# A change to a kernel

A Trainium2 kernel in raw Bass. Each change is traced through the code before it is run; then its result is given, and at the end why.

## The inputs

From the reference program:

~~~python
kernel_name = 'mk_seq_postln_d1_jaxref_r4_a786d5'
_drawn_inputs = setup_inputs
def setup_inputs(seed: int=0):
    np.random.seed(seed)
    _w = jnp.asarray
    def _L0_attn_setup():
        import jax, jax.numpy as jnp
        import numpy as np
        B, N, E, H = (2, 512, 256, 16)
        D = E // H
        LN_EPS = 1e-05
        key = jax.random.key(seed)
        k1, k2 = jax.random.split(key)
        x = jax.random.normal(k1, (B, N, E), dtype=jnp.float32)
        gamma = jnp.ones((E,), dtype=jnp.float32)
        beta = jnp.zeros((E,), dtype=jnp.float32)
        w_qkv = jax.random.normal(k2, (3 * E, E), dtype=jnp.float32) * E ** (-0.5)
        return {'x': x, 'gamma': gamma, 'beta': beta, 'w_qkv': w_qkv}
    _L0_attn_in = _L0_attn_setup()
    def _L0_ffn_setup():
        import jax, jax.numpy as jnp
        import numpy as np
        D_IN, D_HID = (256, 1024)
        def _ternary(key, shape):
            return jax.random.randint(key, shape, -1, 2).astype(jnp.float32)
        def _tlin(x, w, s):
            return jnp.einsum('bsi,oi->bso', x, w) * s
        key = jax.random.key(seed)
        ks = jax.random.split(key, 12)
        inv = lambda fan: 1.0 / np.sqrt(fan).astype(np.float32)
        return {'x': jax.random.normal(ks[0], (4, 512, D_IN), dtype=jnp.float32), 'w1_w': _ternary(ks[1], (D_HID, D_IN)), 'w1_s': jax.random.uniform(ks[2], (D_HID,), dtype=jnp.float32) * inv(D_IN), 'w2_w': _ternary(ks[3], (D_HID, D_IN)), 'w2_s': jax.random.uniform(ks[4], (D_HID,), dtype=jnp.float32) * inv(D_IN), 'h1_w': _ternary(ks[5], (D_HID, D_HID)), 'h1_s': jax.random.uniform(ks[6], (D_HID,), dtype=jnp.float32) * inv(D_HID), 'h2_w': _ternary(ks[7], (D_HID, D_HID)), 'h2_s': jax.random.uniform(ks[8], (D_HID,), dtype=jnp.float32) * inv(D_HID), 'w3_w': _ternary(ks[9], (D_IN, D_HID)), 'w3_s': jax.random.uniform(ks[10], (D_IN,), dtype=jnp.float32) * inv(D_HID)}
    _L0_ffn_in = _L0_ffn_setup()
    _d = {'L0_attn_x': _L0_attn_in['x'], 'L0_attn_gamma': _L0_attn_in['gamma'], 'L0_attn_beta': _L0_attn_in['beta'], 'L0_attn_w_qkv': _L0_attn_in['w_qkv'], 'L0_ffn_w1_w': _L0_ffn_in['w1_w'], 'L0_ffn_w1_s': _L0_ffn_in['w1_s'], 'L0_ffn_w2_w': _L0_ffn_in['w2_w'], 'L0_ffn_w2_s': _L0_ffn_in['w2_s'], 'L0_ffn_h1_w': _L0_ffn_in['h1_w'], 'L0_ffn_h1_s': _L0_ffn_in['h1_s'], 'L0_ffn_h2_w': _L0_ffn_in['h2_w'], 'L0_ffn_h2_s': _L0_ffn_in['h2_s'], 'L0_ffn_w3_w': _L0_ffn_in['w3_w'], 'L0_ffn_w3_s': _L0_ffn_in['w3_s']}
    _x0 = _d['L0_attn_x']
    _d['L0_attn_x'] = jax.random.normal(jax.random.fold_in(jax.random.key(seed), 1), (1, 4096, 256), dtype=_x0.dtype)
    del _x0
    return _d
def setup_inputs(seed=0):
    import zlib
    import numpy as np
    out = dict(_drawn_inputs(seed))
    spreads = {'L0_attn_gamma': (1.0, 0.2), 'L0_attn_beta': (0.0, 0.1)}
    factors = {'L0_ffn_w1_w': 8.0,
     'L0_ffn_w1_s': 8.0,
     'L0_ffn_w2_w': 8.0,
     'L0_ffn_w2_s': 8.0,
     'L0_ffn_h1_w': 8.0,
     'L0_ffn_h1_s': 8.0,
     'L0_ffn_h2_w': 8.0,
     'L0_ffn_h2_s': 8.0,
     'L0_ffn_w3_w': 8.0,
     'L0_ffn_w3_s': 8.0}
    for name, (base, spread) in spreads.items():
        noise = np.random.default_rng([zlib.crc32(name.encode()), seed]).standard_normal(out[name].shape)
        drawn = base * np.exp(spread * noise) if base else spread * noise
        out[name] = jnp.asarray(drawn.astype(out[name].dtype))
    for name, factor in factors.items():
        out[name] = (out[name] * factor).astype(out[name].dtype)
    return out
~~~

## The kernel

This version passes the check below. Parts that the changes do not touch are left out, as marked.

~~~python
import concourse.bass as bass
from concourse import mybir
from contextlib import ExitStack
fp32 = mybir.dt.float32
fp32r = mybir.dt.float32r
bf16 = mybir.dt.bfloat16
int32 = mybir.dt.int32
ALU = mybir.AluOpType
ACT = mybir.ActivationFunctionType
AX = mybir.AxisListType
S, E, H, FF = 4096, 256, 16, 1024
D = E // H
P = 128
EC, FC = E // P, FF // P
QB = 512
NJ = S // QB
TI = QB // P
G, GH = 4, 4
GE = GH * D
# ... lines 20 to 24 left out
ROWS = 4 * D
MROW = P - 2
NST, NMX, NPB = 3, 3, 2
AV_AFTER = 2
NQ = 4
def tiles_of(j):
    return TI * (j + 1)
TBASE = [sum(tiles_of(i) for i in range(j)) for j in range(NJ + 1)]
NT = TBASE[NJ]
def max_unit(j, n):
    h, rest = divmod(n, TI * (j + 1))
    i, c = divmod(rest, j + 1)
    return h, i, c, QB if c < j else P * (i + 1)
NEXT = NJ
def units_of(J):
    return GH * TI * (J % NJ + 1)
class Plan:
    def __init__(self, steps, preps, maxima):
        self.steps, self.preps, self.maxima = steps, preps, maxima
        self.base = {J: sum(units_of(i) for i in maxima if i < J) for J in maxima}
        ahead = [(J, n) for J in maxima for n in range(units_of(J))]
        self.work, at = {}, 0
# ... lines 47 to 49 left out
        for j in steps:
            T = tiles_of(j)
            goal = min(len(ahead), sum(1 for J, _ in ahead if J <= j + 1) + LEAD[j])
            first = NEXT_MAX_AT if j == NJ - 1 else 0
            begin, stop = at, T - STOP[j]
            for t in range(T):
# ... lines 56 to 62 left out
                for J, where in preps.items():
# ... lines 64 to 68 left out
        self.misc = [(kind, J) for J in preps if not preps[J] for kind in ("qk", "v")]
        if not steps:
            self.misc += [("max", J) for J in maxima]
        for _, passes in self.work.values():
            self.misc += passes
        if steps:
            self.misc.append(("acc", NJ - 1))
    def prep_count(self, J):
        return 1 + list(self.preps).index(J)
    def max_count(self, J):
        return 1 + self.maxima.index(J)
ACC_AT = 1
LEAD = [20, 10, 8, 8, 8, 8, 0, GH * TI * 3]
STOP = [0, 0, 0, 0, 0, 0, 3, 0]
NEXT_MAX_AT = 11
WITHIN = {J: (J - 3, 2) for J in range(3, NJ)}
START = Plan([], {NEXT: None, NEXT + 1: None, NEXT + 2: None}, [NEXT, NEXT + 1])
GROUP = Plan(range(NJ), {**WITHIN, NEXT: (NJ - 1, 5), NEXT + 1: (NJ - 1, 9), NEXT + 2: (NJ - 1, 13)},
             list(range(2, NEXT + 2)))
LAST = Plan(range(NJ), WITHIN, list(range(2, NJ)))
def block_kernel(nc, x, gamma, beta, wqkv, w1, s1, w2, s2, h1w, h1s, h2w, h2s, w3, s3, out):
    with ExitStack() as ctx:
        def sb(name, shape, dt=fp32):
            return ctx.enter_context(nc.sbuf_tensor(name, shape, dt))
# ... lines 93 to 97 left out
        with ExitStack() as own:
            def sba(name, shape, dt=fp32):
                return own.enter_context(nc.sbuf_tensor(name, shape, dt))
            xnT = sba("xnT", [P, EC, S])
            KS = sba("KS", [P, GH, S], fp32r)
            QS = sba("QS", [P, NQ, GH, QB], fp32r)
            V = sba("V", [P, S // P, GH, VW])
# ... lines 105 to 107 left out
            normalise(nc, x, gamma, beta, xres, ident, eps, xnT, KS, QS, V, qscale, mask, ident16, banks)
            attend(nc, wqkv, xres, ident, xnT, KS, QS, V, qscale, mask, ident16, banks,
# ... lines 110 to 121 left out
def normalise(nc, x, gamma, beta, xres, ident, eps, xnT, KS, QS, V, qscale, mask, ident16, banks):
    with ExitStack() as ctx:
        def sem(name):
            return ctx.enter_context(nc.semaphore(name))
        def sb(name, shape, dt=fp32):
            return ctx.enter_context(nc.sbuf_tensor(name, shape, dt))
# ... lines 128 to 134 left out
        x_load = [sem(f"x_load{c}") for c in range(NJ)]
# ... lines 136 to 144 left out
        block = ctx.enter_context(nc.Block())
        @block.sync
        def _(sp):
            sp.dma_start(gb[:, 0, :], gamma).then_inc(const_load, 16)
            sp.dma_start(gb[:, 1, :], beta).then_inc(const_load, 16)
            for c in range(NJ):
                sp.dma_start(xres[:, TI * c:TI * (c + 1), :],
                             x[0, QB * c:QB * (c + 1), :].rearrange("(t p) e -> p t e", p=P)).then_inc(x_load[c], 16)
        @block.gpsimd
        def _(pool):
            pool.memset(ident[:, :], 0.0).then_inc(zeroed, 1)
            pool.memset(mask[:, :], 0.0).then_inc(zeroed, 1)
            pool.memset(eps[:, :], EPS).then_inc(consts, 1)
            pool.memset(qscale[:, :], float(D) ** -0.5).then_inc(zeroed, 1)
            pool.wait_ge(zeroed, 3)
            pool.affine_select(out=ident[:, :], in_=ident[:, :], compare_op=ALU.not_equal, fill=1.0, base=0,
                               pattern=[[-1, P]], channel_multiplier=1).then_inc(consts, 1)
            pool.affine_select(out=mask[:, :], in_=mask[:, :], compare_op=ALU.is_ge, fill=MASK, base=0,
                               pattern=[[-1, P]], channel_multiplier=1).then_inc(consts, 1)
            pool.affine_select(out=qscale[:, :], in_=qscale[:, :], compare_op=ALU.is_gt, fill=1.0, base=GE,
                               pattern=[[0, 1]], channel_multiplier=-1).then_inc(consts, 1)
            pool.memset(V[:, :, :, :], 0.0).then_inc(zeroed, 1)
            pool.wait_ge(zeroed, 4)
            pool.memset(V[:, :, :, D:D + 1], 1.0).then_inc(consts, 1)
            pool.wait_ge(consts, 5)
            pool.memset(KS[ROWS:P, :, :].bitcast(fp32), 0.0).then_inc(zeroed, 1)
            pool.wait_ge(zeroed, 5)
            pool.memset(QS[ROWS:P, :, :, :].bitcast(fp32), 0.0).then_inc(zeroed, 1)
            pool.wait_ge(zeroed, 6)
            low = KS[P - 32:P, :, :]
            pool.affine_select(out=low, in_=low.bitcast(fp32), compare_op=ALU.is_gt, fill=1.0, base=MROW - (P - 32),
                               pattern=[[0, GH], [0, S]], channel_multiplier=-1).then_inc(consts, 1)
        @block.scalar
        def _(act):
            act.wait_ge(const_load, 32)
            def deviation(c):
                act.wait_ge(stat_done, 2 * TI * (c + 1))
                act.activation(std[:, :, :], mv[:, :, 1:2], ACT.Sqrt, bias=eps[:, :]).then_inc(std_done, 1)
            act.wait_ge(consts, 1)
            deviation(0)
            for c in range(NJ):
                if c < NJ - 1:
                    deviation(c + 1)
                for f in range(EC):
                    act.wait_ge(xnt_ready, EC * c + f + 1)
                    act.activation(xnT[:, f, QB * c:QB * (c + 1)], banks[(EC * c + f) % 4][:, :], ACT.Identity,
                                   scale=gb[:, 0, f:f + 1], bias=gb[:, 1, f:f + 1]).then_inc(xnt_done, 1)
        @block.vector
        def _(dve):
            for c in range(NJ):
                base = 2 * TI * c
                dve.wait_ge(x_load[c], 16)
                for i in range(TI):
                    dve.bn_stats(stats[:, i, :], xres[:, TI * c + i, :]).then_inc(stat_done, 1)
                dve.wait_ge(stat_done, base + TI)
                for i in range(TI):
                    dve.bn_aggr(mv[:, i, :], stats[:, i, :]).then_inc(stat_done, 1)
                dve.wait_ge(std_done, c + 1)
                dve.reciprocal(rstd[:, :, :], std[:, :, :]).then_inc(rstd_done, 1)
                dve.wait_ge(rstd_done, c + 1)
                if c >= 2:
                    dve.wait_ge(xnt_ready, EC * (c - 1))
                for i in range(TI):
                    dve.tensor_scalar(xn[:, c % 2, i, :], xres[:, TI * c + i, :], mv[:, i, 0:1], rstd[:, i, :],
                                      ALU.subtract, ALU.mult).then_inc(xn_done, 1)
            dve.wait_ge(consts, 2)
            dve.tensor_copy(ident16[:, :], ident[:, :]).then_inc(cast_done, 1)
        @block.tensor
        def _(pe):
            pe.wait_ge(consts, 2)
            for c in range(NJ):
                pe.wait_ge(xn_done, TI * (c + 1))
                for f in range(EC):
                    n = EC * c + f
                    if n >= 4:
                        pe.wait_ge(xnt_done, n - 3)
                    for i in range(TI):
                        last = pe.transpose(banks[n % 4][:, P * i:P * (i + 1)],
                                            xn[:, c % 2, i, P * f:P * (f + 1)], ident[:, :])
                    last.then_inc(xnt_ready, 1)
def attend(nc, wqkv, xres, ident, xnT, KS, QS, V, qscale, mask, ident16, banks, ff_weights, low_bits):
    with ExitStack() as ctx:
        sems = []
        def sem(name):
            sems.append(ctx.enter_context(nc.semaphore(name)))
            return sems[-1]
        def sb(name, shape, dt=fp32):
            return ctx.enter_context(nc.sbuf_tensor(name, shape, dt))
        PR = sb("PR", [P, NPB, GH, QB])
        wg = sb("wg", [P, EC, 3 * GE])
        qk_hi = sb("qk_hi", [P, QB], fp32r)
        qk_lo = sb("qk_lo", [P, QB], fp32r)
        acc_sb = sb("acc_sb", [P, QB])
        pm = sb("pm", [P, GH * TI, NJ])
        rowmax = sb("rowmax", [P, GH * TI])
        mneg = sb("mneg", [P, 2, GH * TI], fp32r)
        mrow = sb("mrow", [2 * GH * TI, P], fp32r)
        recip = sb("recip", [P, TI, GH, 1])
        attn = sb("attn", [P, TI, GH, D])
        low_row = sb("low_row", [1, P])
        low_part = sb("low_part", [P, 1])
        low_max = sb("low_max", [P, 1], int32)
        chunks = [xnT[:, 0, WC * slot:WC * (slot + 1)].bitcast(int32) for slot in range(2)]
        ored = xnT[:, 1, 0:WC].bitcast(int32)
        ST, MX, ACC, MISC = banks[0:NST], banks[NST:NST + NMX], banks[6], banks[7]
        wg_load = sem("wg_load")
        qk_ready = sem("qk_ready")
# ... lines 252 to 257 stand in the diff
        mx_done = sem("mx_done")
        rowmax_done = sem("rowmax_done")
        mneg_hi = sem("mneg_hi")
        mneg_done = sem("mneg_done")
        mt_ready = sem("mt_ready")
        mrow_done = sem("mrow_done")
        max_stacked = sem("max_stacked")
        st_ready = sem("st_ready")
        exp_done = sem("exp_done")
        av_done = sem("av_done")
        acc_done = sem("acc_done")
        at_ready = sem("at_ready")
        recip_done = sem("recip_done")
        attn_done = sem("attn_done")
        res_done = sem("res_done")
        first_chunk = sem("first_chunk")
        chunk_load = [sem(f"chunk_load{i}") for i in range(2)]
        or_done = sem("or_done")
        row_load = sem("row_load")
        def st_count(j, t, h):
            return GH * (TBASE[j] + t) + h + 1
        before_last = GH * TBASE[NJ - 1]
        ST_LAST = [ST[(before_last + s) % NST] for s in range(NST)] + [MX[0]]
        def st_bank(j, t, h):
            n = st_count(j, t, h) - 1
            return ST_LAST[(n - before_last) % len(ST_LAST)] if j == NJ - 1 else ST[n % NST]
        def mx_bank(plan, J, n):
            v = plan.base[J] + n
            return MX[1 + v % (NMX - 1)] if plan.steps and J >= NEXT else MX[v % NMX]
        def tile_count(j, t):
            return TBASE[j] + t + 1
        def weight_chunks():
            for w in ff_weights:
                r = WC // w.shape[1]
                for at in range(0, w.shape[0], P * r):
                    yield w[at:at + P * r, :].rearrange("(p r) f -> p (r f)", r=r).bitcast(int32)
        n_chunks = len(list(weight_chunks()))
        def program(g, plan):
            block = ctx_g.enter_context(nc.Block())
            @block.sync
            def _(sp):
                def load_weights():
                    if NJ - 1 in plan.preps:
# ... lines 301 to 341 stand in the diff
                        if n == 0:
                            sp.dma_start(ored, chunk).then_inc(first_chunk, 16)
                            continue
                        if n >= 3:
                            sp.wait_ge(or_done, n - 2)
                        sp.dma_start(chunks[n % 2], chunk).then_inc(chunk_load[n % 2], 16)
                    sp.wait_ge(or_done, n_chunks + 2)
# ... lines 349 to 363 stand in the diff
                    act.wait_ge(v_ready, count)
                    act.activation(V[:, TI * j:TI * (j + 1), :, 0:D],
                                   MISC[:, 0:TI * GE].rearrange("p (i h d) -> p i h d", i=TI, h=GH),
                                   ACT.Copy).then_inc(v_done, 1)
                def copy_max(J):
                    count = plan.max_count(J)
                    act.wait_ge(mt_ready, count)
# ... lines 371 to 376 stand in the diff
                        act.wait_ge(at_ready, j)
                    act.activation(acc_sb[:, :], ACC[:, :], ACT.Copy).then_inc(acc_done, 1)
                if not plan.steps:
                    for J in plan.preps:
                        high_part(J)
                        copy_v(J)
                    for J in plan.maxima:
                        copy_max(J)
                for j in plan.steps:
                    for t in range(tiles_of(j)):
                        off = max(0, P * (t - TI * j))
                        for h in range(GH):
                            act.wait_ge(st_ready, st_count(j, t, h))
                            if h == 0 and tile_count(j, t) > NPB:
                                act.wait_ge(av_done, tile_count(j, t) - NPB)
                            act.activation(PR[:, t % NPB, h, off:QB], st_bank(j, t, h)[:, off:QB], ACT.Exp)\
                               .then_inc(exp_done, 1)
                        if t == 0 and j > 0:
                            copy_acc(j - 1)
                        for kind, J in plan.work[j, t][1]:
                            if kind != "acc":
                                {"qk": high_part, "v": copy_v, "max": copy_max}[kind](J)
                if plan.steps:
                    copy_acc(NJ - 1)
            @block.vector
            def _(dve):
                def split(J):
# ... lines 404 to 410 stand in the diff
                def maximum(J, n):
                    h, i, c, width = max_unit(J % NJ, n)
                    v = plan.base[J] + n
                    dve.wait_ge(mx_ready, v + 1)
                    dve.reduce_max(pm[:, h * TI + i, c:c + 1], mx_bank(plan, J, n)[:, 0:width], AX.X)\
                       .then_inc(mx_done, 1)
                def row_maximum(J):
                    j, count = J % NJ, plan.max_count(J)
                    dve.wait_ge(mx_done, plan.base[J] + units_of(J))
                    dve.tensor_reduce(rowmax[:, :], pm[:, :, 0:j + 1], axis=AX.X, op=ALU.max).then_inc(rowmax_done, 1)
                    dve.wait_ge(rowmax_done, count)
                    if count > 1:
                        dve.wait_ge(mt_ready, count - 1)
                    dve.tensor_scalar(mneg[:, 0, :], rowmax[:, :], -1.0, None, ALU.mult).then_inc(mneg_hi, 1)
                    dve.wait_ge(mneg_hi, count)
                    dve.scalar_tensor_tensor(out=mneg[:, 1, :], in0=rowmax[:, :], scalar=-1.0,
                                             in1=mneg[:, 0, :].bitcast(fp32), op0=ALU.mult, op1=ALU.subtract)\
                       .then_inc(mneg_done, 1)
                def attention_out(j):
                    dve.wait_ge(at_ready, j + 1)
                    sums = MISC[:, :].rearrange("p (i h w) -> p i h w", i=TI, h=GH)
                    dve.reciprocal(recip[:, :, :, :], sums[:, :, :, D:D + 1]).then_inc(recip_done, 1)
                    dve.wait_ge(recip_done, j + 1)
                    dve.tensor_tensor(attn[:, :, :, :], sums[:, :, :, 0:D],
                                      recip[:, :, :, :].broadcast_to([P, TI, GH, D]), ALU.mult).then_inc(attn_done, 1)
                    dve.wait_ge(attn_done, j + 1)
                    own = xres[:, TI * j:TI * (j + 1), bass.ds(g * GE, GE)]
# ... lines 438 to 455 left out
                if not plan.steps:
                    for J in plan.preps:
# ... lines 458 to 462 left out
                for j in plan.steps:
                    for t in range(tiles_of(j)):
# ... lines 465 to 469 left out
                        for kind, J in passes:
                            if kind == "acc":
                                attention_out(J)
                            if kind == "qk":
# ... lines 474 to 476 left out
                if plan.steps:
                    attention_out(NJ - 1)
            @block.tensor
            def _(pe):
                def misc_free(kind, j):
                    at = plan.misc.index((kind, j))
                    if at == 0:
                        return
                    kind, j = plan.misc[at - 1]
                    if kind == "qk":
                        pe.wait_ge(lo_done, plan.prep_count(j))
                    if kind == "v":
                        pe.wait_ge(v_done, plan.prep_count(j))
                    if kind == "max":
                        pe.wait_ge(mrow_done, plan.max_count(j))
                    if kind == "acc":
                        pe.wait_ge(attn_done, j + 1)
                def project_qk(J):
                    j = J % NJ
                    if J == NEXT:
                        pe.wait_ge(wg_load, 16)
                    misc_free("qk", J)
                    for c in range(EC):
                        last = pe.matmul(MISC[:, :], wg[:, c, 0:2 * GE], xnT[:, c, QB * j:QB * (j + 1)],
                                         start=(c == 0), stop=(c == EC - 1))
                    last.then_inc(qk_ready, 1)
                def project_v(J):
                    j = J % NJ
                    misc_free("v", J)
                    for i in range(TI):
                        at = QB * j + P * i
                        for c in range(EC):
                            last = pe.matmul(MISC[:, GE * i:GE * (i + 1)], xnT[:, c, at:at + P],
                                             wg[:, c, 2 * GE:3 * GE], start=(c == 0), stop=(c == EC - 1))
                    last.then_inc(v_ready, 1)
                def maximum(J, n):
                    j = J % NJ
# ... lines 514 to 520 stand in the diff
                        pe.wait_ge(mx_done, v - NMX + 1)
                    diagonal = c == j
                    bank = mx_bank(plan, J, n)
                    last = pe.matmul(bank[:, 0:width], QS[0:MROW, j % NQ, h, P * i:P * (i + 1)],
                                     KS[0:MROW, h, QB * c:QB * c + width], start=True, stop=not diagonal)
                    if diagonal:
                        last = pe.matmul(bank[:, width - P:width], ident16[:, :], mask[:, :],
                                         start=False, stop=True)
                    last.then_inc(mx_ready, 1)
                def transpose_max(J):
                    misc_free("max", J)
                    pe.wait_ge(mneg_done, plan.max_count(J))
                    pe.transpose(MISC[0:2 * GH * TI, 0:P], mneg[:, :, :].rearrange("p a n -> p (a n)").bitcast(fp32),
                                 ident[:, :]).then_inc(mt_ready, 1)
                def score(j, t, h):
                    off = max(0, P * (t - TI * j))
                    if t == 0 and h == 0 and j in plan.maxima:
                        pe.wait_ge(max_stacked, 32 * plan.max_count(j))
                    count = st_count(j, t, h)
                    if count == before_last + NST + 1:
                        pe.wait_ge(mx_done, plan.base[NJ - 1] + units_of(NJ - 1))
                    elif count > before_last + NST:
                        pe.wait_ge(exp_done, count - NST - 1)
                    elif count > NST:
                        pe.wait_ge(exp_done, count - NST)
                    diagonal = t >= TI * j
                    last = pe.matmul(st_bank(j, t, h)[:, off:QB], KS[:, h, P * t:P * (t + 1)],
                                     QS[:, j % NQ, h, off:QB], start=True, stop=not diagonal)
# ... lines 549 to 552 left out
                def product(j, t):
                    off = max(0, P * (t - TI * j))
                    if t == 0:
                        if j >= 1:
                            pe.wait_ge(acc_done, j)
                        if j in plan.preps:
                            pe.wait_ge(v_done, plan.prep_count(j))
                    pe.wait_ge(exp_done, st_count(j, t, GH - 1))
                    for h in range(GH):
                        last = pe.matmul(ACC[VW * h:VW * (h + 1), off:QB], V[:, t, h, :], PR[:, t % NPB, h, off:QB],
# ... lines 563 to 570 left out
                if not plan.steps:
                    for J in plan.preps:
# ... lines 573 to 579 left out
                for j in plan.steps:
                    for t in range(tiles_of(j)):
                        units, passes = plan.work[j, t]
                        for h in range(GH):
                            score(j, t, h)
                            for J, n in units[len(units) * h // GH:len(units) * (h + 1) // GH]:
# ... lines 586 to 589 left out
                        for kind, J in passes:
                            {"qk": project_qk, "v": project_v, "max": transpose_max, "acc": transpose_acc}[kind](J)
                if plan.steps:
                    product(*last_tile)
                    transpose_acc(NJ - 1)
# ... lines 595 to 603 left out
def feed_forward_exact(nc, w1, s1, w2, s2, h1w, h1s, h2w, h2s, w3, s3, out, xres, ident, eps, banks):
    with ExitStack() as ctx:
        sems = []
        def sem(name, kept=False):
            s = ctx.enter_context(nc.semaphore("e_" + name))
            if not kept:
                sems.append(s)
            return s
        def sb(name, shape, dt=fp32):
            return ctx.enter_context(nc.sbuf_tensor("e_" + name, shape, dt))
# ... lines 614 to 626 left out
        x1T = sb("x1T", [P, 2, EC, QB], fp32r)
        hid = sb("hid", [P, 2, 2, FC, QB], fp32r)
        tmp = sb("tmp", [P, NTMP, QB])
# ... lines 630 to 653 left out
        hi_done = sem("hi_done")
# ... lines 655 to 664 left out
        def program(b):
            block = ctx_b.enter_context(nc.Block())
            @block.sync
            def _(sp):
                for T in range(NB):
                    sp.wait_ge(o_done, T + 1)
                    sp.dma_start(out_v[bass.ds(NB * b + T, 1), :, :, :].rearrange("o p t e -> p (o t) e"),
                                 y[:, :, :]).then_inc(stored, 16)
                sp.wait_ge(stored, 16 * NB)
            @block.gpsimd
            def _(pool):
                pool.wait_ge(stored, 16 * NB)
            @block.scalar
            def _(act):
                def std_x1(T):
                    act.wait_ge(x1_stat, NS * (T + 1))
                    act.activation(std[:, :, :], mv[:, :, 1:2], ACT.Sqrt, bias=eps[:, :]).then_inc(x1_std, 1)
                def std_y(T):
                    act.wait_ge(y_stat, NY * (T + 1))
                    act.activation(ystd[:, :, :], ymv[:, :, 1:2], ACT.Sqrt, bias=eps[:, :]).then_inc(y_std, 1)
                def copy_x1T(T):
                    for f in range(EC):
                        act.wait_ge(x1t_ready, EC * T + f + 1)
                        act.activation(x1T[:, 0, f, :], TB[f][:, :], ACT.Copy).then_inc(x1t_hi, 1)
                def gated_hi(T, o):
                    act.wait_ge(glu_done, FC * T + o + 1)
                    act.activation(hid[:, T % 2, 0, o, :], tmp[:, unit(T, o) % NTMP, :], ACT.Copy).then_inc(hi_done, 1)
                def tmp_free(u):
                    if u >= NTMP:
                        act.wait_ge(parts_done, u - NTMP + 1)
                std_x1(0)
                copy_x1T(0)
                for T in range(NB):
                    for o in range(FC):
                        act.wait_ge(glu_ready, FC * T + o + 1)
                        tmp_free(unit(T, o))
                        act.activation(tmp[:, unit(T, o) % NTMP, :], RING[2 * (o % 3)][:, :], ACT.Silu,
                                       scale=s_sb[:, 0, o:o + 1]).then_inc(silu_done, 1)
                        if o > 0:
                            gated_hi(T, o - 1)
                    gated_hi(T, FC - 1)
                    for n in range(2 * FC):
                        u = unit(T, FC + n)
                        act.wait_ge(hid_ready, 2 * FC * T + n + 1)
                        tmp_free(u)
                        act.activation(tmp[:, u % NTMP, :], RING[(4 + n) % NR][:, :], ACT.Gelu,
                                       scale=s_sb[:, 2 + n // FC, n % FC:n % FC + 1]).then_inc(gelu_done, 1)
                        if n == 4:
                            if T > 0:
                                std_y(T - 1)
                            if T < NB - 1:
                                std_x1(T + 1)
                    if T < NB - 1:
                        copy_x1T(T + 1)
                std_y(NB - 1)
            @block.vector
            def _(dve):
# ... lines 722 to 748 left out
                def low_part(u, buffer, c):
                    dve.wait_ge(hi_done, u + 1)
# ... lines 751 to 780 left out
                for T in range(NB):
# ... lines 782 to 794 left out
                    for n in range(2 * FC):
# ... lines 796 to 798 left out
                        dve.tensor_copy(hid[:, buffer, 0, n % FC, :], tmp[:, u % NTMP, :]).then_inc(hi_done, 1)
# ... lines 800 to 811 left out
            @block.tensor
            def _(pe):
# ... lines 814 to 820 left out
                for T in range(NB):
                    for o in range(FC):
# ... lines 823 to 826 left out
                        for w, at in ((w1_sb, 0), (w2_sb, 1)):
                            for c in range(EC):
                                if o == 0 and at == 0:
                                    pe.wait_ge(x1t_lo, EC * T + c + 1)
                                for part in range(2):
                                    last = pe.matmul(RING[2 * (o % 3) + at][:, :], w[:, c, P * o:P * (o + 1)],
                                                     x1T[:, part, c, :], start=(c == 0 and part == 0),
                                                     stop=(c == EC - 1 and part == 1))
                        last.then_inc(glu_ready, 1)
                    for n in range(2 * FC):
# ... lines 837 to 842 left out
                        for c in range(FC):
                            if o == 0:
                                pe.wait_ge(parts_done, unit(T, FC * layer) + c + 1)
                            for part in range(2):
                                last = pe.matmul(RING[(4 + n) % NR][:, :], w[:, c, P * o:P * (o + 1)],
                                                 hid[:, (T + layer) % 2, part, c, :], start=(c == 0 and part == 0),
                                                 stop=(c == FC - 1 and part == 1))
# ... lines 850 to 853 left out
                    for c in range(FC):
                        pe.wait_ge(parts_done, unit(T, 2 * FC) + c + 1)
                        for i in range(TI):
                            for part in range(2):
                                last = pe.matmul(RING[2 + i][:, 0:E], hid[:, T % 2, part, c, P * i:P * (i + 1)],
                                                 w3_sb[:, c, :], start=(c == 0 and part == 0),
                                                 stop=(c == FC - 1 and part == 1))
                    last.then_inc(y_ready, 1)
        with ExitStack() as ctx_l:
            block = ctx_l.enter_context(nc.Block())
            @block.sync
            def _(sp):
                for v, s in enumerate((s1, s2, h1s, h2s)):
                    sp.dma_start(s_sb[:, v, :], s).then_inc(s_load, 16)
                sp.dma_start(s3_sb[:, :], s3.rearrange("(o e) -> o e", o=1).broadcast_to([P, E])).then_inc(s_load, 16)
                sp.wait_ge(s_load, 16 * 5)
            @block.gpsimd
            def _(pool):
                for n, (dst, src) in enumerate(((w1_sb, w1), (w2_sb, w2), (h1_sb, h1w), (h2_sb, h2w), (w3_sb, w3))):
                    pool.dma_start(dst[:, :, :], src.rearrange("(c p) f -> p c f", p=P)).then_inc(w_load[n], 16)
                for n in range(5):
                    pool.wait_ge(w_load[n], 16)
        out_v = out.rearrange("o (b t p) e -> b p (o t) e", p=P, t=TI)
        with nc.Fori(0, NJ // NB) as b:
# ... lines 878 to 880 left out
def feed_forward(nc, w1, s1, w2, s2, h1w, h1s, h2w, h2s, w3, s3, out, xres, ident, eps, banks):
    with ExitStack() as ctx:
        sems = []
        def sem(name, kept=False):
            s = ctx.enter_context(nc.semaphore(name))
            if not kept:
                sems.append(s)
            return s
        def sb(name, shape, dt=fp32):
            return ctx.enter_context(nc.sbuf_tensor(name, shape, dt))
# ... lines 891 to 898 left out
        x1T = sb("x1T", [P, 2, EC, QB])
        hid = sb("hid", [P, 3, FC, QB])
        gate = sb("gate", [P, 2, QB])
# ... lines 902 to 934 left out
        def program(b):
            block = ctx_b.enter_context(nc.Block())
            @block.sync
            def _(sp):
                for T in range(2):
                    sp.wait_ge(o_done, T + 1)
                    sp.dma_start(out_v[bass.ds(2 * b + T, 1), :, :, :].rearrange("o p t e -> p (o t) e"),
                                 o_sb[:, T, :, :]).then_inc(stored, 16)
                sp.wait_ge(stored, 32)
            @block.scalar
            def _(act):
                def copy_x1T(T):
                    for f in range(EC):
                        act.wait_ge(x1t_ready, EC * T + f + 1)
                        act.activation(x1T[:, T, f, :], TB[f][:, :], ACT.Copy).then_inc(x1t_done, 1)
                def std_x1(T):
                    act.wait_ge(x1_stat, NS * (T + 1))
                    act.activation(std[:, :, :], mv[:, :, 1:2], ACT.Sqrt, bias=eps[:, :]).then_inc(x1_std, 1)
                def std_y(T):
                    act.wait_ge(y_stat, NY * (T + 1))
                    act.activation(ystd[:, :, :], ymv[:, :, 1:2], ACT.Sqrt, bias=eps[:, :]).then_inc(y_std, 1)
                std_x1(0)
                copy_x1T(0)
                for T in range(2):
                    for o in range(FC):
                        n = FC * T + o
                        act.wait_ge(glu_ready, n + 1)
                        if n >= 2:
                            act.wait_ge(glu_done, n - 1)
                        act.activation(gate[:, n % 2, :], RING[2 * (o % 3)][:, :], ACT.Silu,
                                       scale=s_sb[:, 0, o:o + 1]).then_inc(silu_done, 1)
                    if T == 0:
                        std_x1(1)
                    else:
                        std_y(0)
                    for layer in range(2):
                        for o in range(FC):
                            n = FC * layer + o
                            act.wait_ge(hid_ready, 2 * FC * T + n + 1)
                            if T == 1 and layer == 1 and o == 0:
                                act.wait_ge(y_ready, TI)
                            act.activation(hid[:, layer + 1, o, :], RING[(4 + n) % NR][:, :], ACT.Gelu,
                                           scale=s_sb[:, 2 + layer, o:o + 1]).then_inc(gelu_done, 1)
                    if T == 0:
                        copy_x1T(1)
                    else:
                        std_y(1)
            @block.vector
            def _(dve):
# ... lines 984 to 1033 left out
            @block.tensor
            def _(pe):
# ... lines 1036 to 1078 left out
        with ExitStack() as ctx_l:
            block = ctx_l.enter_context(nc.Block())
            @block.sync
            def _(sp):
                for v, s in enumerate((s1, s2, h1s, h2s)):
                    sp.dma_start(s_sb[:, v, :], s).then_inc(s_load, 16)
                sp.dma_start(s3_sb[:, :], s3.rearrange("(o e) -> o e", o=1).broadcast_to([P, E])).then_inc(s_load, 16)
                for n, (dst, src) in enumerate(((w1_sb, w1), (w2_sb, w2), (h1_sb, h1w), (h2_sb, h2w), (w3_sb, w3))):
                    sp.dma_start(dst[:, :, :], src.rearrange("(c p) f -> p c f", p=P)).then_inc(w_load[n], 16)
                sp.wait_ge(s_load, 16 * 5)
                for n in range(5):
                    sp.wait_ge(w_load[n], 16)
        out_v = out.rearrange("o (b t p) e -> b p (o t) e", p=P, t=TI)
        with nc.Fori(0, NJ // 2) as b:
# ... lines 1093 to 1096 left out
def kernel(**inputs):
# ... lines 1098 to 1101 left out
    w = _np.asarray(inputs["L0_attn_w_qkv"]).reshape(3, G, GE, EC, P)
    wqkv = _np.ascontiguousarray(w.transpose(1, 4, 3, 0, 2).reshape(G, P, EC * 3 * GE))
# ... lines 1104 to 1116 left out
    for name, a in laid.items():
        a = _np.ascontiguousarray(a)
        arrays[f"in_{name}_dram"] = a
        args.append(nc.dram_tensor(f"in_{name}_dram", a.shape, _mybir.dt.from_np(a.dtype), kind="ExternalInput").ap())
    for i, (shape, dtype) in enumerate(_OUTS):
        args.append(nc.dram_tensor(f"out_{i}_dram", shape, _mybir.dt.from_np(_np.dtype(dtype)), kind="ExternalOutput").ap())
# ... lines 1123 to 1125 left out
~~~

## The check

Each version is built for the chip and then run in the instruction-level simulator with its race detector on. The run must end, and the outputs must be finite and agree with the reference within bounds. A version can fail by a data race, a semaphore race, a deadlock, NaN or inf, wrong values, a read of memory that it has not written, or a refusal by the build. The simulator fills memory that was never written with NaN and refuses most reads of bytes that still belong to an earlier tile.

## Change 1, to the kernel above

~~~diff
--- before.py
+++ after.py
@@ -252,6 +252,7 @@
         hi_done = sem("hi_done")
         lo_done = sem("lo_done")
         stacked = sem("stacked")
+        k_stacked = sem("k_stacked")
         v_ready = sem("v_ready")
         v_done = sem("v_done")
         mx_ready = sem("mx_ready")
@@ -301,41 +302,24 @@
                         sp.wait_ge(v_ready, plan.prep_count(NJ - 1))
                     sp.dma_start(wg[:, :, :], wqkv[bass.ds(g + 1, 1), :, :].rearrange("o p (c f) -> p (o c) f", c=EC))\
                       .then_inc(wg_load, 16)
-                def stack(j, part, rows_q, rows_k):
-                    for r in rows_q:
-                        for h in range(GH):
-                            sp.dma_start(QS[r * D:(r + 1) * D, j % NQ, h, :].bitcast(fp32),
-                                         part[h * D:(h + 1) * D, :].bitcast(fp32)).then_inc(stacked, 16)
-                    for r in rows_k:
-                        for h in range(GH):
-                            sp.dma_start(KS[r * D:(r + 1) * D, h, QB * j:QB * (j + 1)].bitcast(fp32),
-                                         part[GE + h * D:GE + (h + 1) * D, :].bitcast(fp32)).then_inc(stacked, 16)
-                def stack_block(J):
-                    sp.wait_ge(hi_done, plan.prep_count(J))
-                    stack(J % NJ, qk_hi, (0, 2), (0, 1))
-                    sp.wait_ge(lo_done, plan.prep_count(J))
-                    stack(J % NJ, qk_lo, (1, 3), (2, 3))
-                def stack_max(J):
-                    j = J % NJ
-                    sp.wait_ge(mrow_done, plan.max_count(J))
-                    for part in range(2):
-                        sp.dma_start(QS[MROW + part:MROW + part + 1, j % NQ, :, :].bitcast(fp32),
-                                     mrow[part * GH * TI:(part + 1) * GH * TI, :].bitcast(fp32)).then_inc(max_stacked, 16)
+                def stack_q(J):
+                    for done, part, rows in ((hi_done, qk_hi, (0, 2)), (lo_done, qk_lo, (1, 3))):
+                        sp.wait_ge(done, plan.prep_count(J))
+                        for r in rows:
+                            for h in range(GH):
+                                sp.dma_start(QS[r * D:(r + 1) * D, J % NJ % NQ, h, :].bitcast(fp32),
+                                             part[h * D:(h + 1) * D, :].bitcast(fp32)).then_inc(stacked, 16)
                 if not plan.steps:
                     load_weights()
                     for J in plan.preps:
-                        stack_block(J)
-                    for J in plan.maxima:
-                        stack_max(J)
+                        stack_q(J)
                 for j in plan.steps:
                     for t in range(tiles_of(j)):
                         if (j, t) == (NJ - 3, 0) and NEXT in plan.preps:
                             load_weights()
                         for kind, J in plan.work[j, t][1]:
                             if kind == "qk":
-                                stack_block(J)
-                            if kind == "max":
-                                stack_max(J)
+                                stack_q(J)
                 if plan is LAST:
                     sp.wait_ge(v_ready, plan.prep_count(NJ - 1))
                     for n, chunk in enumerate(weight_chunks()):
@@ -349,15 +333,27 @@
                     sp.dma_start(low_row[:, :], low_part[:, :]).then_inc(row_load, 16)
                 if NEXT in plan.preps:
                     sp.wait_ge(wg_load, 16)
-                sp.wait_ge(stacked, 16 * 32 * len(plan.preps))
+                sp.wait_ge(stacked, 16 * 16 * len(plan.preps))
+                sp.wait_ge(k_stacked, 16 * 16 * len(plan.preps))
                 sp.wait_ge(max_stacked, 32 * len(plan.maxima))
+            @block.gpsimd
+            def _(pool):
+                for J in plan.preps:
+                    j = J % NJ
+                    for done, part, rows in ((hi_done, qk_hi, (0, 1)), (lo_done, qk_lo, (2, 3))):
+                        pool.wait_ge(done, plan.prep_count(J))
+                        for r in rows:
+                            for h in range(GH):
+                                pool.dma_start(KS[r * D:(r + 1) * D, h, QB * j:QB * (j + 1)].bitcast(fp32),
+                                               part[GE + h * D:GE + (h + 1) * D, :].bitcast(fp32)).then_inc(k_stacked, 16)
             @block.scalar
             def _(act):
                 def high_part(J):
                     count = plan.prep_count(J)
                     act.wait_ge(qk_ready, count)
                     if count > 1:
-                        act.wait_ge(stacked, 16 * 32 * (count - 1))
+                        act.wait_ge(stacked, 16 * 16 * (count - 1))
+                        act.wait_ge(k_stacked, 16 * 16 * (count - 1))
                     act.activation(qk_hi[:, :], MISC[:, :], ACT.Copy, scale=qscale[:, :]).then_inc(hi_done, 1)
                 def copy_v(J):
                     j, count = J % NJ, plan.prep_count(J)
@@ -371,6 +367,11 @@
                     if count > 1:
                         act.wait_ge(max_stacked, 32 * (count - 1))
                     act.activation(mrow[:, :], MISC[0:2 * GH * TI, 0:P], ACT.Copy).then_inc(mrow_done, 1)
+                    act.wait_ge(mrow_done, count)
+                    for part in range(2):
+                        act.dma_start(QS[MROW + part:MROW + part + 1, J % NJ % NQ, :, :].bitcast(fp32),
+                                      mrow[part * GH * TI:(part + 1) * GH * TI, :].bitcast(fp32))\
+                           .then_inc(max_stacked, 16)
                 def copy_acc(j):
                     act.wait_ge(av_done, tile_count(j, tiles_of(j) - 1))
                     if j >= 1:
@@ -404,7 +405,8 @@
                     count = plan.prep_count(J)
                     dve.wait_ge(hi_done, count)
                     if count > 1:
-                        dve.wait_ge(stacked, 16 * 32 * (count - 1))
+                        dve.wait_ge(stacked, 16 * 16 * (count - 1))
+                        dve.wait_ge(k_stacked, 16 * 16 * (count - 1))
                     dve.scalar_tensor_tensor(out=qk_lo[:, :], in0=MISC[:, :], scalar=qscale[:, :],
                                              in1=qk_hi[:, :].bitcast(fp32), op0=ALU.mult, op1=ALU.subtract)\
                        .then_inc(lo_done, 1)
@@ -514,7 +516,8 @@
                     h, i, c, width = max_unit(j, n)
                     v = plan.base[J] + n
                     if n == 0 and J in plan.preps:
-                        pe.wait_ge(stacked, 16 * 32 * plan.prep_count(J))
+                        pe.wait_ge(stacked, 16 * 16 * plan.prep_count(J))
+                        pe.wait_ge(k_stacked, 16 * 16 * plan.prep_count(J))
                     if plan.steps and J >= NEXT:
                         pe.wait_ge(mx_done, v if n == 0 and J == NEXT else v - NMX + 2)
                     elif v >= NMX:
~~~

### Trace

1. Hunks, in order.
   - A semaphore `k_stacked` is added through `sem`.
   - `stack`, `stack_block` and `stack_max` leave sync. `stack_q` keeps only QS rows 0–63, on `stacked`.
   - The closing waits become `16 * 16 * len(plan.preps)` on both `stacked` and `k_stacked`.
   - A gpsimd program copies KS rows 0–63 from `qk_hi` and `qk_lo`.
   - `high_part` and `split` wait on both semaphores before reusing `qk_hi` or `qk_lo`.
   - `copy_max` waits on its own `mrow_done`, then issues the two QS rows 126 and 127 from the scalar queue.
   - PE `maximum` waits on both semaphores.

2. Counts. `stack_q` issues 2 parts × 2 rows × 4 heads = 16 DMAs of +16, so 256 per prep. The gpsimd loop gives the same 256. The old 32 DMAs gave 512. In START with 3 preps the final waits are 768 and 768; GROUP has 5 + 3 = 8 preps, 2048; LAST has 5, 1280. Each target is the exact total. `max_stacked` remains 2 × 16 = 32 per maximum: START 64, GROUP 8 × 32 = 256 (J = 2 to 9), LAST 6 × 32 = 192.

3. Row map. The old call `stack(J % NJ, qk_hi, (0, 2), (0, 1))` put hi in Q rows 0, 2 and K rows 0, 1; lo went to Q 1, 3 and K 2, 3. The new tuples are Q `(0, 2)`/`(1, 3)` and K `(0, 1)`/`(2, 3)`. The source slices `part[h * D:...]` and `part[GE + h * D:...]` are unchanged. All 64 rows of each are written, with the same values.

4. Does the gpsimd order match prep order? The loop is `for J in plan.preps`, and `prep_count` is the index in that same dict. In GROUP the steps meet J = 3 at (0, 2), 4 at (1, 2), up to 7 at (4, 2), then 8, 9, 10 in step 7 at 5, 9, 13. That is dict order, so waits on `hi_done` of 1..8 rise together with the scalar engine's increments.

5. Can one increment stand in for another on `k_stacked`? DMAs on one queue need not finish in order, and the Trainium skill's DMA page warns that a shared semaphore can be filled by a later DMA's early engine completions. For prep count n the waited value is 256n. Prep n + 1 on gpsimd starts after `pool.wait_ge(done, n + 1)` with `done = hi_done`. That increment comes from `high_part`, which first runs `act.wait_ge(stacked, 256n)` and `act.wait_ge(k_stacked, 256n)`. No DMA of prep n + 1 exists before 256n is reached on either semaphore, so reaching it means every earlier byte landed. The same two lines gate sync's `stack_q`.

6. Reuse of `qk_hi` and `qk_lo`. Second trip: `high_part` waits 256 on both, so both queues' reads of `qk_hi` have landed; `split` waits 256 on both before overwriting `qk_lo`. A middle trip, n = 4, waits 768 on each. Last in GROUP, n = 8, waits 1792. The first trip of the next program has no such wait, but sync's closing waits for both totals stand ahead of the block's end.

7. KS overwritten while still being read? Gpsimd's first write of prep J follows `hi_done`, which follows `qk_ready` from `project_qk`. Matmuls complete in program order, so every earlier score and maximum has been read. At (7, 5), NEXT writes KS columns 0–511, key tiles 0–3; the scores of step 7 have already passed tile 5. Units of block 7 also read those columns; `score` waits for all their `mx_done` at count `before_last + NST + 1`, which is tile 0, h = 3. At t = 9, tiles 4–7 are past; at 13, tiles 8–11. This chain never depended on which queue issued the copy.

8. QS slots. J = 3 at step 0 writes slot 3, last used by block 7 of the previous program, if that program has steps. J = 4 at step 1 writes slot 0 after step 0's scores. NEXT..NEXT+2 write slots 0, 1, 2 during step 7, which reads slot 3. Nothing live is overwritten.

9. Reads after the writes. `maximum(J, 0)` waits 256 × count on both semaphores, covering Q and K of J and, cumulatively, earlier blocks. `score(j, 0, 0)` waits `max_stacked`, and the max row exists only after that block's units ran, hence after step 5's waits. J = 2 in GROUP, and blocks 0 and 1, were prepped in the preceding program, whose final waits cover them. NEXT+2, prepped without a maximum, is covered the same way.

10. The scalar queue's max rows. A DMA on that queue could read `mrow` before the activation has written it. `act.wait_ge(mrow_done, count)` sits between, waiting on the activation's own completion increment. Overwriting `mrow` next time waits `max_stacked` at 32 × (count − 1), the context line just above the activation. This also keeps `max_stacked` free of mixed increments. The slot's old readers precede `transpose_max` on PE, and `mt_ready` carries that to scalar. Rows 126 and 127 do not meet `stack_q`'s rows 0–63, nor `maximum`'s `QS[0:MROW]`.

11. Could scalar block itself? `mrow_done` comes from the instruction just before it, and a DMA issue waits on no engine. `high_part` now needs gpsimd, which needs only `hi_done` and `lo_done` of the previous prep. `split` of that prep needs `hi_done` and earlier stacks. The chain runs backward in count, without a cycle. PE's `maximum` is likewise fed by earlier passes.

12. What does sync lose? Without `stack_max`, it may reach `load_weights` at (5, 0) sooner. That still waits `v_ready` for prep 7, so `wg` has no reader left. In LAST it reaches the chunk loads into `xnT` sooner; `sp.wait_ge(v_ready, plan.prep_count(NJ - 1))` stands there, and `project_v(7)` is the last printed reader of `xnT`. The or-reduction's vector lines are left out; its buffers are still handed over by `first_chunk`, `chunk_load` and `or_done`.

13. Legality. The gpsimd copies have both sides bitcast to fp32, so no cast arises, and [16, 512] goes to [16, 512] in SBUF. The max copy keeps its previous shapes and moves from one hardware-descriptor queue to the other. No DMA transposes, and none touches PSUM. Gpsimd descriptor generation can be delayed by vector port use, which costs time only.

14. Clearing between programs. `sem` appends `k_stacked` to `sems`; the clearing lines 595–603 are left out. Sync's final `k_stacked` total implies gpsimd passed all its waits, and the `max_stacked` total implies the scalar engine's added waits passed.

15. Weighing. No fault is found. The riskiest access is gpsimd's read of `qk_hi`/`qk_lo` against their next overwrite, now split over two queues; `act.wait_ge(k_stacked, 16 * 16 * (count - 1))` and its vector twin close it. What remains uncertain is the unseen clearing code. The forecast is a pass.

Verdict before the run: it passes the check (chance of passing: 88 in 100).

### Result

The version failed with a semaphore race.

~~~text
SemaphoreRace: Pool (I-7445) drains, which waits for semaphore $123 k_stacked to reach 2816, the software DGE's count for the DMAs it queued on it, but the semaphore is at 2048 after being decremented or cleared without a dma_reset: on hardware Pool is still waiting (dma_reset the semaphore before clearing it).
~~~

## Trying a fix

The message concerns Pool's drain. 2816 is what the software DGE counts for DMAs queued on `k_stacked`, and 2048 is the semaphore's value. START queues 3 preps × 256 = 768 and GROUP queues 8 × 256 = 2048, together 2816. A clear between programs, likely in left-out lines 595–603, removed START's 768 from the semaphore but not from that count. The added `pool.dma_start(...)` on a semaphore registered in `sems` set this off; steps 2 and 14 counted each program separately and missed it. A repair must reset the software count before the clear, or keep it off a cleared semaphore. The clearing lines are not printed, so the K copies go to the scalar hardware queue, where `max_stacked` already counts. Q stays on sync, K and maxima stay off sync, and the separate semaphore remains. No other printed Pool DMA in `attend` has this slip.

~~~diff
--- before.py
+++ after.py
@@ -337,18 +337,8 @@
                 sp.wait_ge(k_stacked, 16 * 16 * len(plan.preps))
                 sp.wait_ge(max_stacked, 32 * len(plan.maxima))
-            @block.gpsimd
-            def _(pool):
-                for J in plan.preps:
-                    j = J % NJ
-                    for done, part, rows in ((hi_done, qk_hi, (0, 1)), (lo_done, qk_lo, (2, 3))):
-                        pool.wait_ge(done, plan.prep_count(J))
-                        for r in rows:
-                            for h in range(GH):
-                                pool.dma_start(KS[r * D:(r + 1) * D, h, QB * j:QB * (j + 1)].bitcast(fp32),
-                                               part[GE + h * D:GE + (h + 1) * D, :].bitcast(fp32)).then_inc(k_stacked, 16)
             @block.scalar
             def _(act):
                 def high_part(J):
-                    count = plan.prep_count(J)
+                    j, count = J % NJ, plan.prep_count(J)
                     act.wait_ge(qk_ready, count)
                     if count > 1:
@@ -356,4 +346,10 @@
                         act.wait_ge(k_stacked, 16 * 16 * (count - 1))
                     act.activation(qk_hi[:, :], MISC[:, :], ACT.Copy, scale=qscale[:, :]).then_inc(hi_done, 1)
+                    for done, part, rows in ((hi_done, qk_hi, (0, 1)), (lo_done, qk_lo, (2, 3))):
+                        act.wait_ge(done, count)
+                        for r in rows:
+                            for h in range(GH):
+                                act.dma_start(KS[r * D:(r + 1) * D, h, QB * j:QB * (j + 1)].bitcast(fp32),
+                                              part[GE + h * D:GE + (h + 1) * D, :].bitcast(fp32)).then_inc(k_stacked, 16)
                 def copy_v(J):
                     j, count = J % NJ, plan.prep_count(J)
~~~

No software DGE count remains on `k_stacked`, so Pool has nothing to drain there. Totals stay 256 per prep and every reuse wait stands. The new risk is that scalar blocks on `lo_done` inside `high_part`. `split` needs only this prep's `hi_done` and earlier stacks, and `project_v` likely waits for it before `copy_v` anyway, so a cycle is unlikely. The left-out vector order and clearing lines are the remaining doubt. Chance of passing: 88 in 100.

The patched version passed the check.

The pass confirms that the repair works in the check; the patched version was not run on a chip. The patch cures the fault. It gives up the gpsimd queue, and scalar now waits for `lo_done` before its next work. "`split` needs only this prep's `hi_done` and earlier stacks" omits vector's earlier instructions. A `dma_reset` before the clear, likely in lines left out, is the other place, untested.

## Why change 1 failed

The rule that decides the case comes from the message: a semaphore that Pool's DMAs increment needs its software DGE count reset, as by a `dma_reset`, before it is cleared if a later Pool drain waits for that count, because the software DGE keeps its own count for it. Before the change, the stacking DMAs in `attend` were issued from sync, so no such count stood behind `stacked`.

By the message Pool would still be waiting on hardware; no chip was run. The lines that clear or decrement the semaphore are not printed, so their place is inferred; that no `dma_reset` came first is what the message reports.

The trace in hindsight. Step 14 stopped short: "Sync's final `k_stacked` total implies gpsimd passed all its waits" holds for the printed waits, but the step assumed that a semaphore at its full total may be cleared like any other, and did not ask what else keeps a count of Pool's DMAs.

Step 13 weighs the casts and the vector port for the move to gpsimd, but not the count that the software DGE keeps. Step 15 names the unseen clearing code as the doubt, yet it ranks the reuse of `qk_hi` and `qk_lo` as the riskiest access, and its forecast of a pass was wrong.

Step 2 already held 768 and 2048 but treated each program alone. The printed code hinted at the clear: `sems.append(...)` collects the semaphore, each plan's waits start again from zero, and the change adds Pool's first DMAs to `attend`'s printed code with no `dma_reset` beside them. The `kept=False` parameter in `feed_forward_exact` shows that a semaphore there can be kept out of the `sems` list.

The patched version keeps the totals of step 2 and the row map of step 3, and it passed.

To carry over. When a change puts DMAs on gpsimd, check whether their semaphore is later cleared or decremented and whether a `dma_reset` comes before that. A wait for the full total does not replace it.
